# A change to a kernel

A Trainium2 kernel in raw Bass. Each change is traced through the code before it is run; then its result is given, and at the end why.

## The inputs

The reference program's inputs, by name, type and shape:

~~~text
x: float32 [8192, 64]
adj: int32 [8192, 8192]
L0_gnn_entity_embs: float32 [8192, 64]
L0_gnn_W: float32 [64, 64]
L0_gnn_a: float32 [128, 1]
L1_gnn_W: float32 [2, 64, 64]
L1_gnn_lin_w: float32 [2, 128, 32]
L1_gnn_lin_b: float32 [2, 32]
L1_gnn_attn: float32 [2, 32, 1]
L1_gnn_mlp_w: float32 [192, 64]
L1_gnn_mlp_b: float32 [64]
~~~

## The kernel

This version passes the check below. Parts that the changes do not touch are left out, as marked.

~~~python
from contextlib import ExitStack
import concourse.bass as bass
from concourse import mybir
ALU = mybir.AluOpType
ACT = mybir.ActivationFunctionType
F32 = mybir.dt.float32
BF16 = mybir.dt.bfloat16
FP8 = mybir.dt.float8e4
I32 = mybir.dt.int32
U8 = mybir.dt.uint8
ONE8 = 56
AX = mybir.AxisListType.X
P = 128
N = 8192
C = 64
HID = 32
CE = C + 1
NT = N // P
# ... lines 19 to 25 stand in the diff
NLAYER = 3
ALPHA = 0.2
# ... lines 28 to 54 stand in the diff
        at.setdefault(u * T_UNITS // UNITS, []).append(u)
    return at
UNIT_AT = unit_slots()
UNIT_AT_0 = {(u + 1) * T_UNITS // UNITS: [u] for u in range(UNITS)}
def build(nc, x, adj, ent, W0, a0, W12, lin_w, lin_b, attn, mlp_w, mlp_b, out):
    with ExitStack() as ctx:
        def sb(name, shape, dt=F32):
            return ctx.enter_context(nc.sbuf_tensor(name, shape, dt))
        def ps(name, shape, dt=F32):
            return ctx.enter_context(nc.psum_tensor(name, shape, dt))
        def sem(name):
            return ctx.enter_context(nc.semaphore(name))
        mask_d = nc.dram_tensor("mask_d", [NB, CH, P, RT * CW], U8).ap()
        uv_d = nc.dram_tensor("uv_d", [NLAYER, 2, N], F32).ap()
        xy_d = nc.dram_tensor("xy_d", [2, N, 2 * C], F32).ap()
        mask = sb("mask", [P, 2, CH, RT, CW], U8)
# ... lines 71 to 78 stand in the diff
        z = sb("z", [P, RT, C])
# ... lines 80 to 90 stand in the diff
        pw = sb("pw", [P, RT, CH])
        w4 = sb("w4", [P, RT])
        ns = sb("ns", [P, RT])
        nm = sb("nm", [P, RT])
# ... lines 95 to 97 left out
        mrow = sb("mrow", [3, 2, BI], BF16)
        rden = sb("rden", [P, RT])
        mom = sb("mom", [P, RT])
        mom2 = sb("mom2", [P, RT])
# ... lines 102 to 108 stand in the diff
        att = sb("att", [C, 2, HID])
        lbx = sb("lbx", [HID, 2, CE])
        attc = sb("attc", [HID, 2, 2])
        wld = xin[0:C, 0:NLAYER, 0:C]
        junk = sb("junk", [P, 2, CW], U8)
        ident = sb("ident", [P, P])
        identb = sb("identb", [P, P], BF16)
# ... lines 116 to 122 stand in the diff
        miscAb = miscA[:, :].bitcast(BF16)
        s_w = sem("weights_landed")
        s_zero = sem("memsets_done")
        s_const = sem("constants_done")
        s_wt = sem("w_turned")
# ... lines 128 to 138 stand in the diff
        s_fsum = sem("feature_sum_done")
        s_fsume = sem("feature_sum_out")
        s_start = sem("layer_start_done")
        s_stage = [sem(f"adjacency_landed{i}") for i in range(RT)]
        s_mask = sem("mask_unit_made")
        s_unit = sem("unit_minimum_done")
        s_mload = [sem(f"mask_loaded{i}") for i in range(2 * CH)]
# ... lines 146 to 154 stand in the diff
        s_startseq = sem("layer_start_steps")
        s_headseq = sem("head_steps")
        s_tailseq = [sem(f"tail_steps{l}") for l in range(NLAYER)]
# ... lines 158 to 163 stand in the diff
        s_ex = sem("tail_exp_done")
        s_mom = sem("variance_done")
# ... lines 166 to 169 left out
        s_om = sem("next_products")
        s_oe = sem("next_products_out")
# ... lines 172 to 174 left out
        s_rstd2 = sem("last_rstd_done")
        s_fin = sem("result_done")
# ... lines 177 to 184 stand in the diff
            body(2, 0, True, True)
            with eng.Fori(0, (NB - 4) // 2) as k:
                body(2 * k + 3, 1, True, True)
                body(2 * k + 4, 0, True, True)
            body(NB - 1, 1, False, True)
        adj_v = adj.rearrange("(b r p) (c w) -> b c r p w", r=RT, p=P, w=CW)
        x_v = x.rearrange("(b r p) c -> b p r c", r=RT, p=P)
        ent_v = ent.rearrange("(b r p) c -> b p r c", r=RT, p=P)
# ... lines 193 to 196 left out
        def _(sp):
            n_w = 0
            def w_load(dst, src):
                sp.dma_start(dst, src).then_inc(s_w, 16)
            sp.wait_ge(s_zero, 4)
            w_load(wld[:, 0, :], W0)
            w_load(wld[:, 1:3, :], W12.rearrange("l f g -> f l g"))
            w_load(wcat[0:C, 0:2, 0:C], W12.rearrange("l f g -> f l g"))
            w_load(wcat[0:C, :, C + 2:WC], mlp_w.rearrange("(l f) g -> f l g", l=NLAYER))
            w_load(wcat[C:CE, 0, C + 2:WC], mlp_b.rearrange("(o g) -> o g", o=1))
            with nc.allow_non_contiguous_dma(reason="a few hundred weights"):
# ... lines 208 to 210 left out
                for l in range(2):
                    w_load(att[:, l, :], attn[l].rearrange("h o -> o h").broadcast_to([C, HID]))
# ... lines 213 to 218 stand in the diff
            def xin_load(l, b):
                if l == 0:
                    sp.dma_start(xin[:, :, 0:C], x_v[b]).then_inc(s_xin, 16)
                else:
                    sp.dma_start(xin[:, :, :], xy_v[l - 1, b]).then_inc(s_xin, 16)
            def xin_free(l, b):
                if isinstance(b, int) and b == 0 and l != 1:
                    return
                if l < 2:
                    sp.wait_ge(s_x1, 16 * blk(l, b))
                else:
                    sp.wait_ge(s_mom2, b)
            def units(l, b, par):
                for u in range(UNITS):
                    c, r = divmod(u, RT)
                    if l == 0:
                        if not (isinstance(b, int) and b == 0 and c == 0):
                            sp.wait_ge(s_mask, blk(0, b) * UNITS + u - RT + 1)
                        sp.dma_start(stage[:, r, :], adj_v[b, c, r]).then_inc(s_stage[r], 16)
                        if r == RT - 1 and c > 0:
                            store(b, c - 1, par)
                    elif r == 0:
                        sp.dma_start(mask[:, par, c, :, :].rearrange("p r w -> p (r w)"),
# ... lines 242 to 244 left out
            def store(b, c, par):
                sp.wait_ge(s_mask, (b * CH + c + 1) * RT)
                sp.dma_start(mask_d[b, c], mask[:, par, c, :, :].rearrange("p r w -> p (r w)")).then_inc(
                    s_mst[par * CH + c], 16)
# ... lines 249 to 269 stand in the diff
                def body(b, par, head, tail):
                    if tail:
                        xin_free(l, b - 1)
# ... lines 273 to 290 stand in the diff
        def _(pool):
            for n, (m, v) in enumerate((
                    (wcat[:, :, :], 0.0), (wt[:, :, :], 0.0), (lbx[:, :, :], 0.0), (attc[:, :, :], 0.0),
                    (half[:, :], -0.5), (ones[:, :], 1.0), (ones3[:, :], 1.0), (ht[C:CE, :], 1.0),
                    (feat[:, :, :, C:CE], 1.0), (identb[:, :], 0.0), (nbig[:, :], 0.0), (ident[:, :], 0.0))):
                nc.gpsimd.memset(m, v).then_inc(s_zero, 1)
                pool.wait_ge(s_zero, n + 1)
# ... lines 298 to 314 stand in the diff
                    pool.wait_ge(s_mom2, b + 1)
                    nc.gpsimd.tensor_tensor(rstd[:, :], mom2[:, :], half[:, :], ALU.pow).then_inc(s_rstd2, 1)
                    pool.wait_ge(s_fin, b + 1)
                    nc.gpsimd.dma_start(out_v[b], pj[:, :, :]).then_inc(s_out, 16)
            for l in range(NLAYER):
                with pool.Fori(0, NB) as b:
                    tail(l, b)
        @block.scalar
        def _(act):
# ... lines 324 to 374 stand in the diff
                nc.scalar.activation(e[:, :, :], e[:, :, :], ACT.Exp).then_inc(s_ex, 1)
            def columns_out(l, b):
# ... lines 377 to 394 stand in the diff
                        elif not (isinstance(b, int) and b == 0 and l == 0):
                            act.wait_ge(s_y, blk(l, b))
# ... lines 397 to 407 stand in the diff
                if t == T_EXP:
                    tail_exp(l, b)
# ... lines 410 to 439 stand in the diff
            pe.wait_ge(s_const, 3)
            pe.wait_ge(s_w, 16 * 14)
            pe.wait_ge(s_setup, SEQ_SETUP)
            for l in range(NLAYER):
# ... lines 444 to 504 stand in the diff
                    for r in range(RT):
                        mm = nc.tensor.transpose(miscA[:, r * CE:(r + 1) * CE], acc_s[:, r * P:(r + 1) * P],
                                                 ident[0:CE, 0:CE])
                    mm.then_inc(s_gt, 1)
                if t == T_HT:
                    for r in range(RT):
# ... lines 511 to 517 stand in the diff
                                pe.wait_ge(s_oe, 4 * blk(l, b))
                        else:
                            pe.wait_ge(s_oe, 4 * blk(l, b) + 1)
                        for r in range(2):
                            mm = nc.tensor.matmul(miscB[:, r * WC:(r + 1) * WC],
# ... lines 523 to 537 stand in the diff
                    mm = nc.tensor.matmul(miscB[:, 0:CE], ones[:, :], feat[:, l % 2, j, :], start=(j == 0),
# ... lines 539 to 561 stand in the diff
        @block.vector
        def _(dve):
            dv = nc.vector
            def step(ins, seq, n):
                ins.then_inc(seq, 1)
                dve.wait_ge(seq, n)
            dve.wait_ge(s_w, 16 * 14)
            for l in range(2):
                for s in range(2):
# ... lines 571 to 582 stand in the diff
                if l > 0 and r == 0:
                    landed = 16 * ((b - par) // 2 + 1) if isinstance(b, int) else 8 * (b - par) + 16
                    dve.wait_ge(s_mload[par * CH + c], 16 * (l - 1) * (NB // 2) + landed)
                    dv.memset(st[:, 8 + c:9 + c], 0.0)
                dv.tensor_tensor_reduce(out=junk[:, u % 2, :], in0=mask[:, par, c, r, :], in1=vw[:, c * CW:(c + 1) * CW],
                                        scale=1.0, scalar=2.0, op0=ALU.add, op1=ALU.min,
                                        accum_out=pw[:, r, c:c + 1]).then_inc(s_unit, 1)
            def head(l, b, par):
                at = blk(l, b) * SEQ_HEAD
                dve.wait_ge(s_unit, (blk(l, b) + 1) * UNITS)
                step(dv.tensor_reduce(w4[:, :], pw[:, :, :], AX, ALU.min), s_headseq, at + 1)
                step(dv.tensor_scalar(emp[:, par, :], w4[:, :], 1.0, None, ALU.is_ge), s_headseq, at + 2)
                step(dv.scalar_tensor_tensor(ns[:, :], w4[:, :], st[:, 4:5], nuv[:, bass.ds(b * RT, RT)], ALU.mult,
# ... lines 596 to 602 stand in the diff
                step(dv.tensor_copy(parts[:, :, 0], nm[:, :]), s_headseq, at + 6)
                step(dv.tensor_tensor(r1[:, :], nm[:, :], parts[:, :, 0], ALU.subtract), s_headseq, at + 7)
                step(dv.tensor_copy(parts[:, :, 1], r1[:, :]), s_headseq, at + 8)
                step(dv.tensor_tensor(nm[:, :], r1[:, :], parts[:, :, 1], ALU.subtract), s_headseq, at + 9)
                dv.tensor_copy(parts[:, :, 2], nm[:, :]).then_inc(s_split, 1)
            def spread(a):
                return a.rearrange("p (r o) -> p r o", o=1).broadcast_to([P, RT, C])
            def row_sums_to_means(src, seq, at):
                step(dv.tensor_reduce(mom[:, :], src, AX, ALU.add), seq, at + 1)
                step(dv.tensor_scalar(mom[:, :], mom[:, :], 1.0 / C, None, ALU.mult), seq, at + 2)
            def variances(src):
                for r in range(RT):
                    ins = dv.tensor_tensor_reduce(out=z[:, r, :], in0=src[:, r, :], in1=src[:, r, :], scale=1.0 / C,
                                                  scalar=EPS, op0=ALU.mult, op1=ALU.add, accum_out=mom2[:, r:r + 1])
                return ins
            def tail_aggregate(l, b, par):
                seq, at = s_tailseq[l], b * SEQ_TAIL[l]
                dve.wait_ge(s_gt, blk(l, b) + 1)
                dve.wait_ge(s_fsume, l + 1)
                for r in range(RT):
                    ins = dv.scalar_tensor_tensor(g[:, r, :], fsum[:, :], emp[:, par, r:r + 1],
                                                  miscA[:, r * CE:(r + 1) * CE], ALU.mult, ALU.add)
                step(ins, seq, at + 1)
                step(dv.reciprocal(rden[:, :], g[:, :, C]), seq, at + 2)
                step(dv.tensor_tensor(z[:, :, :], g[:, :, 0:C], spread(rden[:, :]), ALU.mult), seq, at + 3)
                dve.wait_ge(s_xin, 16 * (blk(l, b) + 1))
                if l == 0:
                    step(dv.tensor_tensor(z[:, :, :], z[:, :, :], xin[:, :, 0:C], ALU.add), seq, at + 4)
                if not (l == 0 and isinstance(b, int) and b == 0):
                    dve.wait_ge(s_htt, blk(l, b))
                dv.tensor_scalar(hn[:, :, :], z[:, :, :], 0.0, -1.0, ALU.max, ALU.add)
                dv.tensor_scalar(e[:, :, :], z[:, :, :], 0.0, None, ALU.min).then_inc(s_ga, 1)
            def tail_features(l, b):
                seq, at = s_tailseq[l], b * SEQ_TAIL[l] + (4 if l == 0 else 3)
                dve.wait_ge(s_ex, blk(l, b) + 1)
                step(dv.tensor_tensor(hn[:, :, :], hn[:, :, :], e[:, :, :], ALU.add), seq, at + 1)
                if l == 0:
                    step(dv.tensor_tensor(hn[:, :, :], hn[:, :, :], xin[:, :, 0:C], ALU.add), seq, at + 2)
                    row_sums_to_means(hn[:, :, :], seq, at + 2)
                    step(dv.tensor_tensor(hn[:, :, :], hn[:, :, :], spread(mom[:, :]), ALU.subtract), seq, at + 5)
                    variances(hn).then_inc(s_mom, 1)
                else:
                    step(dv.tensor_scalar(z[:, :, :], xin[:, :, 0:C], ALPHA, None, ALU.mult), seq, at + 2)
                    dv.scalar_tensor_tensor(hn[:, :, :], hn[:, :, :], 1.0 - ALPHA, z[:, :, :], ALU.mult,
                                            ALU.add).then_inc(s_h, 1)
            def tail_norm(b):
                dve.wait_ge(s_rstd, b + 1)
                dv.tensor_tensor(hn[:, :, :], hn[:, :, :], spread(rstd[:, :]), ALU.mult).then_inc(s_h, 1)
            def tail_output(l, b):
                dve.wait_ge(s_oe, 4 * blk(l, b) + 2)
                yb = xin[:, :, C:2 * C]
                if l == 0:
                    dve.wait_ge(s_h, blk(l, b) + 1)
                    dv.tensor_copy(xin[:, :, 0:C], hn[:, :, :])
                    dv.tensor_tensor(yb, hn[:, :, :], pj[:, :, :], ALU.add).then_inc(s_y, 1)
                elif l == 1:
                    dv.tensor_tensor(yb, yb, pj[:, :, :], ALU.add).then_inc(s_y, 1)
                else:
                    seq, at = s_tailseq[l], b * SEQ_TAIL[l] + 5
                    step(dv.tensor_tensor(pj[:, :, :], yb, pj[:, :, :], ALU.add), seq, at + 1)
                    row_sums_to_means(pj[:, :, :], seq, at + 1)
                    step(dv.tensor_tensor(pj[:, :, :], pj[:, :, :], spread(mom[:, :]), ALU.subtract), seq, at + 4)
                    variances(pj).then_inc(s_mom2, 1)
            def tail_result(b):
                dve.wait_ge(s_rstd2, b + 1)
                dv.tensor_tensor(pj[:, :, :], pj[:, :, :], spread(rstd[:, :]), ALU.mult).then_inc(s_fin, 1)
            def tail_step(l, b, par, t):
                if t == T_A:
                    tail_aggregate(l, b, par)
                if t == T_B:
                    tail_features(l, b)
                if t == T_C and l == 0:
                    tail_norm(b)
                if t == T_Y:
# ... lines 677 to 689 stand in the diff
                dve.wait_ge(s_vb, 16 * (l + 1))
                step(dv.tensor_reduce(st[:, 0:1], vw[:, :], AX, ALU.max), s_startseq, at + 1)
                step(dv.tensor_reduce(st[:, 1:2], vw[:, :], AX, ALU.min), s_startseq, at + 2)
                step(dv.tensor_tensor(st[:, 2:3], st[:, 1:2], st[:, 0:1], ALU.subtract), s_startseq, at + 3)
                step(dv.tensor_scalar(st[:, 2:3], st[:, 2:3], 1.001, -1e-30, ALU.mult, ALU.add), s_startseq, at + 4)
                step(dv.reciprocal(st[:, 3:4], st[:, 2:3]), s_startseq, at + 5)
                step(dv.tensor_scalar(st[:, 4:5], st[:, 2:3], -1.0, None, ALU.mult), s_startseq, at + 6)
# ... lines 697 to 707 stand in the diff
                    if l * NB * UNITS + u > 1:
# ... lines 709 to 719 stand in the diff
                            if l == 0:
                                for u in range(UNITS + 1):
                                    if t == u * T_UNITS // UNITS:
# ... lines 723 to 726 left out
                                        else:
                                            dv.memset(st[:, 8:9], 0.0)
                                        if u > 0:
                                            unit_min(l, b + 1, 1 - par, u - 1)
                            else:
                                for u in UNIT_AT.get(t, []):
# ... lines 733 to 740 stand in the diff
def kernel(**inputs):
    import numpy as _np
# ... lines 743 to 755 left out
~~~

## The check

Each version is built for the chip and then run in the instruction-level simulator with its race detector on. The run must end, and the outputs must be finite and agree with the reference within bounds. A version can fail by a data race, a semaphore race, a deadlock, NaN or inf, wrong values, a read of memory that it has not written, or a refusal by the build. The simulator fills memory that was never written with NaN and refuses most reads of bytes that still belong to an earlier tile.

## Change 1, to the kernel above

~~~diff
--- before.py
+++ after.py
@@ -19,7 +19,6 @@
 BI = 512
 RT = BI // P
 NB = N // BI
-PAIRS = NT // 2
 CH = 4
 CW = N // CH
 UNITS = CH * RT
@@ -28,27 +27,32 @@
 BIG = 9.0e15
 EPS = 1e-5
 TS = 4
-ZS = 2
+ES = 4
+LAG = 2
+ON_ACT = (frozenset(j for j in range(NT) if j % 5 in (1, 3)), frozenset(), frozenset())
 WC = 2 * C + 2
 SEQ_SETUP = 4
-SEQ_START = 8
+SEQ_PREP = 4
+SEQ_START = 10
 SEQ_HEAD = 9
 SEQ_TAIL = (9, 5, 9)
-T_EVAC = 3
-T_TURN = 4
-T_A = 5
-T_EXP = 7
-T_B = 8
-T_C = 10
-T_HT = 12
-T_HTE = 13
-T_OUT = 14
-T_OUTE = 15
-T_Y = 17
-T_D = 19
-T_UNITS = 24
-T_HEAD = 25
-T_HEADT = 27
+T_EVAC = 6
+T_TURN = 8
+T_A = 10
+T_EXP = 14
+T_B = 17
+T_C = 20
+T_HT = 24
+T_HTE = 26
+T_OUT = 28
+T_OUTE = 30
+T_Y = 35
+T_D = 39
+T_UNITS = 48
+T_HEAD = 50
+T_HEADT = 53
+T_ROWS = 55
+T_UA = 58
 def unit_slots():
     at = {}
     for u in range(UNITS):
@@ -71,8 +75,10 @@
         stage = sb("stage", [P, RT, CW], I32)
         vw = sb("vw", [P, N])
         feat = sb("feat", [P, 2, NT, CE])
-        score = sb("score", [P, TS, 2, BI])
+        prob = sb("prob", [P, TS, BI])
         ub = sb("ub", [P, 2, BI])
+        cb = sb("cb", [P, 2, BI])
+        ua = sb("ua", [P, 2, BI])
         xin = sb("xin", [P, RT, 2 * C])
         acc_s = sb("acc_s", [CE, BI])
         g = sb("g", [P, RT, CE])
@@ -80,11 +86,13 @@
         e = sb("e", [P, RT, C])
         hn = sb("hn", [P, RT, C])
         ht = sb("ht", [CE, BI])
-        uvrow = sb("uvrow", [2, BI])
+        uvrow = sb("uvrow", [2 * RT, P])
+        uvrow0 = z[0:NT, :, :].rearrange("t r c -> t (r c)").rearrange("t (s p) -> t s p", s=2)
+        vu = sb("vu", [P, 2, RT])
         pj = sb("pj", [P, RT, C])
-        v8col = sb("v8col", [P, 2, NT])
-        v2col = sb("v2col", [P, 2, NT])
-        ucol = sb("ucol", [P, 2, NT])
+        v8col = sb("v8col", [P, NT])
+        v2col = sb("v2col", [P, NT])
+        vucol = sb("vucol", [P, 2, 2, NT])
         nuv = sb("nuv", [P, NT])
         st = sb("st", [P, 16])
         fsum = sb("fsum", [P, CE])
@@ -102,7 +110,8 @@
         half = sb("half", [P, RT])
         rstd = sb("rstd", [P, RT])
         wcat = sb("wcat", [CE, NLAYER, WC])
-        wuv0 = sb("wuv0", [CE, 2])
+        w0row = sb("w0row", [P, 2, C])
+        q0 = e[0:C, :, :].rearrange("f r c -> f (r c)").rearrange("f (s p) -> f s p", s=2)
         wt = sb("wt", [C, NLAYER, CE])
         q = sb("q", [C, NLAYER, 2])
         lin = sb("lin", [C, 2, 2, HID])
@@ -116,7 +125,7 @@
         nbig = sb("nbig", [P, P], BF16)
         ones = sb("ones", [P, P])
         ones3 = sb("ones3", [3, P], BF16)
-        zps = ps("zps", [P, ZS, 2, BI])
+        eps = ps("eps", [P, ES, BI])
         acc = ps("acc", [P, 2, BI])
         miscA = ps("miscA", [P, BI])
         miscB = ps("miscB", [P, BI])
@@ -128,11 +137,13 @@
         s_wte = sem("w_turned_out")
         s_wuv = sem("wuv_done")
         s_wcat = sem("wcat_done")
-        s_pin = [sem("prep_ent_landed"), sem("prep_x_landed")]
-        s_ptr = sem("prep_turned")
+        s_x0 = sem("x_landed")
+        s_q0 = sem("a_spread")
+        s_w0 = sem("w0row_done")
+        s_w0e = sem("w0row_out")
+        s_prep = sem("prep_steps")
+        s_pt = sem("prep_turned")
         s_pte = sem("prep_turned_out")
-        s_pmm = sem("prep_products")
-        s_pout = sem("prep_products_out")
         s_feat0 = sem("entity_features_landed")
         s_vb = sem("v_rows_landed")
         s_uvst = sem("uv_rows_stored")
@@ -146,9 +157,10 @@
         s_mst = [sem(f"mask_stored{i}") for i in range(2 * CH)]
         s_ub = [sem("ub_landed0"), sem("ub_landed1")]
         s_xin = sem("xin_landed")
-        s_z = sem("z_built")
-        s_lr = sem("leaky_done")
-        s_add = sem("scores_done")
+        s_prime = sem("banks_primed")
+        s_fill = sem("scores_started_by_dve")
+        s_filla = sem("scores_started_by_act")
+        s_z = sem("scores_masked")
         s_p = sem("probs_done")
         s_main = sem("probs_used")
         s_setup = sem("setup_steps")
@@ -158,6 +170,9 @@
         s_split = sem("maxima_split")
         s_mt = sem("maxima_turned")
         s_mte = sem("maxima_rows_out")
+        s_cb = sem("maxima_spread")
+        s_cbe = sem("maxima_spread_out")
+        s_ua = sem("ua_done")
         s_acce = sem("sums_out")
         s_gt = sem("sums_turned")
         s_ga = sem("tail_a_done")
@@ -177,8 +192,15 @@
         s_out = sem("result_stored")
         def blk(l, b):
             return l * NB + b
-        def pair(l, b, t):
-            return (l * NB + b) * PAIRS + t
+        def tile(l, b, j):
+            return (l * NB + b) * NT + j
+        def started(l, b, j, on_act):
+            def some(k, n):
+                return sum((i in ON_ACT[k]) == on_act for i in range(n))
+            return NB * sum(some(k, NT) for k in range(l)) + b * some(l, NT) + some(l, j + 1)
+        def ub_count(l, b, par):
+            in_layer = 16 * ((b - par) // 2 + 1) if isinstance(b, int) else 8 * (b - par) + 16
+            return 16 * l * (NB // 2) + in_layer
         def blocks(eng, body):
             body(0, 0, True, False)
             body(1, 1, True, True)
@@ -213,6 +235,7 @@
                     w_load(lbx[:, l, C:CE], lin_b[l].rearrange("(h o) -> h o", o=1))
                     w_load(attc[:, l, 1:2], attn[l])
             sp.dma_start(feat[:, 0, :, 0:C], ent.rearrange("(t p) c -> p t c", p=P)).then_inc(s_feat0, 16)
+            sp.dma_start(feat[:, 1, :, 0:C], x.rearrange("(t p) c -> p t c", p=P)).then_inc(s_x0, 16)
             def ub_load(l, b, par):
                 sp.dma_start(ub[:, par, :], uv_d[l, 1:2, bass.ds(b * BI, BI)].broadcast_to([P, BI])).then_inc(
                     s_ub[par], 16)
@@ -249,21 +272,14 @@
             for l in range(NLAYER):
                 if l == 0:
                     units(0, 0, 0)
-                    def rows(b):
-                        for s, (dst, src) in enumerate(((g[:, :, 0:C], ent_v), (z[:, :, :], x_v))):
-                            sp.dma_start(dst, src[b]).then_inc(s_pin[s], 16)
-                    rows(0)
-                    with sp.Fori(1, NB) as b:
-                        sp.wait_ge(s_ptr, 2 * b)
-                        rows(b)
-                    sp.wait_ge(s_uvst, 16 * 2 * NB)
+                    sp.wait_ge(s_uvst, 32)
                 else:
-                    sp.wait_ge(s_z, pair(l, 0, 0))
+                    sp.wait_ge(s_z, tile(l, 0, 0))
                     if l == 1:
                         for i in range(2 * CH):
                             sp.wait_ge(s_mst[i], 16 * NB // 2)
                     units(l, 0, 0)
-                    sp.wait_ge(s_uvst, 16 * (2 * NB + NB * l))
+                    sp.wait_ge(s_uvst, 32 * (1 + NB * l))
                     sp.wait_ge(s_x1, 16 * NB * l)
                 sp.dma_start(vw[:, :], uv_d[l, 0:1, :].broadcast_to([P, N])).then_inc(s_vb, 16)
                 ub_load(l, 0, 0)
@@ -273,18 +289,16 @@
                         xin_load(l, b - 1)
                     if head:
                         first = isinstance(b, int) and b == 0
-                        if l > 0 and not first:
-                            sp.wait_ge(s_z, pair(l, b, 0))
+                        if not (l == 0 and first):
+                            sp.wait_ge(s_z, tile(l, b, 0))
+                        ub_load(l, b + 1, 1 - par)
                         units(l, b + 1, 1 - par)
-                        if not (l == 0 and first):
-                            sp.wait_ge(s_lr, pair(l, b, 0))
-                        ub_load(l, b + 1, 1 - par)
                 blocks(sp, body)
                 xin_free(l, NB - 1)
                 xin_load(l, NB - 1)
             for i in range(2 * CH):
                 sp.wait_ge(s_mst[i], 16 * NB // 2)
-            sp.wait_ge(s_uvst, 16 * 4 * NB)
+            sp.wait_ge(s_uvst, 32 * (1 + 2 * NB))
             sp.wait_ge(s_x1, 16 * 2 * NB)
             sp.wait_ge(s_out, 16 * NB)
         @block.gpsimd
@@ -298,17 +312,19 @@
             for m, v in ((ident, 1.0), (identb, 1.0), (nbig, -BIG)):
                 nc.gpsimd.affine_select(out=m[:, :], in_=m[:, :], compare_op=ALU.not_equal, fill=v, base=0,
                                         pattern=[[-1, P]], channel_multiplier=1).then_inc(s_const, 1)
-            with pool.Fori(0, NB) as b:
-                for s in range(2):
-                    pool.wait_ge(s_pout, 2 * b + s + 1)
-                    nc.gpsimd.dma_start(uv_d[0, s:s + 1, bass.ds(b * BI, BI)], score[0:1, 0, s, :]).then_inc(s_uvst, 16)
+            pool.wait_ge(s_pte, 1)
+            for s in range(2):
+                nc.gpsimd.dma_start(uv_d[0, s].rearrange("(t p) -> t p", p=P), uvrow0[:, s, :]).then_inc(s_uvst, 16)
             def tail(l, b):
                 if l == 0:
                     pool.wait_ge(s_mom, blk(l, b) + 1)
                     nc.gpsimd.tensor_tensor(rstd[:, :], mom2[:, :], half[:, :], ALU.pow).then_inc(s_rstd, 1)
                 if l < 2:
                     pool.wait_ge(s_oe, 4 * blk(l, b) + 4)
-                    nc.gpsimd.dma_start(uv_d[l + 1, :, bass.ds(b * BI, BI)], uvrow[:, :]).then_inc(s_uvst, 16)
+                    for s in range(2):
+                        nc.gpsimd.dma_start(
+                            uv_d[l + 1, s, bass.ds(b * BI, BI)].rearrange("(r p) -> r p", p=P),
+                            uvrow[s * RT:(s + 1) * RT, :]).then_inc(s_uvst, 16)
                     pool.wait_ge(s_y, blk(l, b) + 1)
                     nc.gpsimd.dma_start(xy_v[l, b], xin[:, :, :]).then_inc(s_x1, 16)
                 else:
@@ -324,51 +340,32 @@
             for l in range(NLAYER):
                 act.wait_ge(s_wt, l + 1)
                 nc.scalar.activation(wt[:, l, 0:C], miscA[0:C, 0:C], ACT.Copy).then_inc(s_wte, 1)
-            for l in range(NLAYER):
-                act.wait_ge(s_wuv, l + 1)
-                dst = wuv0[:, :] if l == 0 else wcat[:, l - 1, C:C + 2]
-                nc.scalar.activation(dst, miscA[0:CE, 0:2], ACT.Copy).then_inc(s_wcat, 1)
-            def first_scores(b):
-                for s in range(2):
-                    act.wait_ge(s_ptr, 2 * b + s + 1)
-                    nc.scalar.activation(ht[0:C, :], miscA[0:C, :], ACT.Copy).then_inc(s_pte, 1)
-                    act.wait_ge(s_pmm, 2 * b + s + 1)
-                    if s == 0:
-                        nc.scalar.activation(v8col[:, 0, bass.ds(b * RT, RT)], miscA[:, 0:RT], ACT.Copy,
-                                             scale=1.0 - ALPHA)
-                        nc.scalar.activation(v2col[:, 0, bass.ds(b * RT, RT)], miscA[:, 0:RT], ACT.Copy,
-                                             scale=ALPHA)
-                    else:
-                        nc.scalar.activation(ucol[:, 0, bass.ds(b * RT, RT)], miscA[:, 0:RT], ACT.Copy)
-                    if not (isinstance(b, int) and b == 0):
-                        act.wait_ge(s_uvst, 32 * b)
-                    nc.scalar.activation(score[0:1, 0, s, :], miscB[0:1, :], ACT.Copy).then_inc(s_pout, 1)
-            first_scores(0)
-            with act.Fori(1, NB) as b:
-                first_scores(b)
-            def leaky(l, b, t, par):
-                g_ = pair(l, b, t)
-                if not (l == 0 and isinstance(b, int) and b == 0 and t < TS):
-                    act.wait_ge(s_main, g_ - TS + 1)
-                if t == 0:
+            for l in range(1, NLAYER):
+                act.wait_ge(s_wuv, l)
+                nc.scalar.activation(wcat[:, l - 1, C:C + 2], miscA[0:CE, 0:2], ACT.Copy).then_inc(s_wcat, 1)
+            act.wait_ge(s_w0, 1)
+            nc.scalar.activation(w0row[:, :, :], miscB[:, 0:2 * C].rearrange("p (s c) -> p s c", s=2),
+                                 ACT.Copy).then_inc(s_w0e, 1)
+            act.wait_ge(s_pt, 1)
+            nc.scalar.activation(uvrow0, miscA[0:NT, 0:2 * P].rearrange("t (s p) -> t s p", s=2),
+                                 ACT.Copy).then_inc(s_pte, 1)
+            def start_scores(l, b, j, par):
+                if not (l == 0 and isinstance(b, int) and b == 0 and j < ES):
+                    act.wait_ge(s_p, tile(l, b, j) - ES + 1)
+                elif j == min(ON_ACT[l]):
+                    act.wait_ge(s_prime, 1)
+                if j == min(ON_ACT[l]):
                     act.wait_ge(s_ub[par], ub_count(l, b, par))
-                for jj in range(2):
-                    j = 2 * t + jj
-                    ins = nc.scalar.activation(score[:, t % TS, jj, :], ub[:, par, :], ACT.Relu,
-                                               bias=v8col[:, l % 2, j:j + 1], scale=1.0 - ALPHA)
-                ins.then_inc(s_lr, 1)
-            def ub_count(l, b, par):
-                return 16 * (l * (NB // 2)) + (16 * ((b - par) // 2 + 1) if isinstance(b, int) else
-                                               8 * (b - par) + 16)
-            def probs(l, b, t):
-                act.wait_ge(s_add, pair(l, b, t) + 1)
-                for jj in range(2):
-                    j = 2 * t + jj
-                    sc = score[:, t % TS, jj, :]
-                    ins = nc.scalar.activation(sc, sc, ACT.Exp, bias=v2col[:, l % 2, j:j + 1])
-                ins.then_inc(s_p, 1)
+                nc.scalar.activation(eps[:, j % ES, :], ub[:, par, :], ACT.Relu, bias=v8col[:, j:j + 1],
+                                     scale=1.0 - ALPHA).then_inc(s_filla, 1)
+            def probs(l, b, j):
+                if not (l == 0 and isinstance(b, int) and b == 0 and j < TS):
+                    act.wait_ge(s_main, tile(l, b, j) - TS + 1)
+                act.wait_ge(s_z, tile(l, b, j) + 1)
+                nc.scalar.activation(prob[:, j % TS, :], eps[:, j % ES, :], ACT.Exp,
+                                     bias=v2col[:, j:j + 1]).then_inc(s_p, 1)
             def sums_out(l, b, par):
-                act.wait_ge(s_main, pair(l, b, PAIRS))
+                act.wait_ge(s_main, tile(l, b, NT))
                 nc.scalar.activation(acc_s[:, :], acc[0:CE, par, :], ACT.Copy).then_inc(s_acce, 1)
             def tail_exp(l, b):
                 act.wait_ge(s_ga, blk(l, b) + 1)
@@ -377,18 +374,16 @@
                 act.wait_ge(s_htt, blk(l, b) + 1)
                 nc.scalar.activation(ht[0:C, :], miscA[0:C, :], ACT.Copy).then_inc(s_hte, 1)
             def products_out(l, b, i):
-                n = 4 * blk(l, b) + i + 1
-                act.wait_ge(s_om, n)
+                act.wait_ge(s_om, 4 * blk(l, b) + i + 1)
                 if i < 2:
                     v = miscB[:, 0:2 * WC].rearrange("p (r w) -> p r w", w=WC)
                     if l < 2:
                         d = (l + 1) % 2
                         nc.scalar.activation(feat[:, d, bass.ds(b * RT + 2 * i, 2), 0:C], v[:, :, 0:C], ACT.Copy)
-                        nc.scalar.activation(v8col[:, d, bass.ds(b * RT + 2 * i, 2)], v[:, :, C], ACT.Copy,
-                                             scale=1.0 - ALPHA)
-                        nc.scalar.activation(v2col[:, d, bass.ds(b * RT + 2 * i, 2)], v[:, :, C], ACT.Copy,
-                                             scale=ALPHA)
-                        nc.scalar.activation(ucol[:, d, bass.ds(b * RT + 2 * i, 2)], v[:, :, C + 1], ACT.Copy)
+                        nc.scalar.activation(vucol[:, d, :, bass.ds(b * RT + 2 * i, 2)].rearrange("p s r -> p r s"),
+                                             v[:, :, C:C + 2], ACT.Copy)
+                        nc.scalar.activation(vu[:, :, 2 * i:2 * i + 2].rearrange("p s r -> p r s"),
+                                             v[:, :, C:C + 2], ACT.Copy)
                     if i == 0:
                         if l == 2 and not (isinstance(b, int) and b == 0):
                             act.wait_ge(s_out, 16 * b)
@@ -397,11 +392,14 @@
                     nc.scalar.activation(pj[:, 2 * i:2 * i + 2, :], v[:, :, C + 2:WC], ACT.Copy).then_inc(
                         s_oe, 3 if l == 2 and i == 1 else 1)
                 elif l < 2:
-                    act.wait_ge(s_uvst, 16 * (2 * NB + blk(l, b)))
-                    nc.scalar.activation(uvrow[:, :], miscB[0:2, :], ACT.Copy).then_inc(s_oe, 2)
+                    act.wait_ge(s_uvst, 32 * (1 + blk(l, b)))
+                    nc.scalar.activation(uvrow[:, :], miscB[0:2 * RT, 0:P], ACT.Copy).then_inc(s_oe, 2)
             def maxima_out(l, b, par):
                 act.wait_ge(s_mt, blk(l, b) + 1)
                 nc.scalar.activation(mrow[:, par, :], miscAb[0:3, 0:BI], ACT.Copy).then_inc(s_mte, 1)
+            def rows_out(l, b, par):
+                act.wait_ge(s_cb, blk(l, b) + 1)
+                nc.scalar.activation(cb[:, par, :], miscA[:, :], ACT.Copy).then_inc(s_cbe, 1)
             def tail_step(l, b, par, t):
                 if t == T_EVAC:
                     sums_out(l, b, par)
@@ -410,30 +408,30 @@
                 if t == T_HTE:
                     columns_out(l, b)
                 for i in range(3 if l < 2 else 2):
-                    if t == T_OUTE + i:
+                    if t == T_OUTE + 2 * i:
                         products_out(l, b, i)
             for l in range(NLAYER):
                 act.wait_ge(s_fsum, l + 1)
                 nc.scalar.activation(fsum[:, :], miscB[:, 0:CE], ACT.Copy).then_inc(s_fsume, 1)
                 maxima_out(l, 0, 0)
-                leaky(l, 0, 0, 0)
+                rows_out(l, 0, 0)
                 def body(b, par, head, tail):
-                    for t in range(PAIRS):
+                    for t in range(NT):
+                        if t in ON_ACT[l]:
+                            start_scores(l, b, t, par)
                         if t > 0:
                             probs(l, b, t - 1)
                         elif tail:
-                            probs(l, b - 1, PAIRS - 1)
+                            probs(l, b - 1, NT - 1)
                         if tail:
                             tail_step(l, b - 1, 1 - par, t)
                         if head and t == T_HEADT:
                             maxima_out(l, b + 1, 1 - par)
-                        if t + 1 < PAIRS:
-                            leaky(l, b, t + 1, par)
-                        elif head:
-                            leaky(l, b + 1, 0, 1 - par)
+                        if head and t == T_ROWS:
+                            rows_out(l, b + 1, 1 - par)
                 blocks(act, body)
-                probs(l, NB - 1, PAIRS - 1)
-                for t in range(PAIRS):
+                probs(l, NB - 1, NT - 1)
+                for t in range(NT):
                     tail_step(l, NB - 1, 1, t)
         @block.tensor
         def _(pe):
@@ -444,61 +442,56 @@
                 if l:
                     pe.wait_ge(s_wte, l)
                 nc.tensor.transpose(miscA[0:C, 0:C], wld[:, l, :], ident[0:C, 0:C]).then_inc(s_wt, 1)
+            for i in range(ES):
+                for r in range(RT):
+                    mm = nc.tensor.matmul(eps[:, i, r * P:(r + 1) * P], identb[:, :], identb[:, :], start=(r == 0),
+                                          stop=(r == RT - 1), skip_group_check=True)
+            mm.then_inc(s_prime, 1)
             pe.wait_ge(s_wte, NLAYER)
-            for l in range(NLAYER):
-                if l:
-                    pe.wait_ge(s_wcat, l)
-                mm = nc.tensor.matmul(miscA[0:CE, 0:2], wt[:, l, :], q[:, l, :], start=True, stop=(l == 0))
-                if l:
-                    mm = nc.tensor.matmul(miscA[0:CE, 0:2], lbx[:, l - 1, :], attc[:, l - 1, :], start=False,
-                                          stop=True)
-                mm.then_inc(s_wuv, 1)
-            pe.wait_ge(s_wcat, NLAYER)
-            for b in range(NB):
-                for s in range(2):
-                    src = g if s == 0 else z
-                    if b or s:
-                        pe.wait_ge(s_pout, 2 * b + s)
-                    pe.wait_ge(s_pin[s], 16 * b + 16)
-                    for r in range(RT):
-                        mm = nc.tensor.transpose(miscA[0:C, r * P:(r + 1) * P], src[:, r, 0:C], ident[:, :])
-                    mm.then_inc(s_ptr, 1)
-                    pe.wait_ge(s_pte, 2 * b + s + 1)
-                    for r in range(RT):
-                        nc.tensor.matmul(miscA[:, r:r + 1], ht[:, r * P:(r + 1) * P], wuv0[:, s:s + 1],
-                                         start=True, stop=True)
-                    nc.tensor.matmul(miscB[0:1, :], wuv0[:, s:s + 1], ht[:, :], start=True,
-                                     stop=True).then_inc(s_pmm, 1)
-            def build_z(l, b, t, par):
-                g_ = pair(l, b, t)
-                if not (l == 0 and isinstance(b, int) and b == 0 and t < ZS):
-                    pe.wait_ge(s_add, g_ - ZS + 1)
-                if t == 0:
-                    pe.wait_ge(s_mte, blk(l, b) + 1)
-                for jj in range(2):
-                    j = 2 * t + jj
-                    zt = zps[:, t % ZS, jj, :]
-                    c, o = divmod(j * P, CW)
-                    nc.tensor.matmul(zt, ones3[:, :], mrow[:, par, :], start=True, stop=False)
-                    for r in range(RT):
-                        mm = nc.tensor.matmul(zt[:, r * P:(r + 1) * P], mask[:, par, c, r, o:o + P].bitcast(FP8), nbig[:, :],
-                                              start=False, stop=(r == RT - 1))
+            for l in range(1, NLAYER):
+                if l > 1:
+                    pe.wait_ge(s_wcat, l - 1)
+                nc.tensor.matmul(miscA[0:CE, 0:2], wt[:, l, :], q[:, l, :], start=True, stop=False)
+                nc.tensor.matmul(miscA[0:CE, 0:2], lbx[:, l - 1, :], attc[:, l - 1, :], start=False,
+                                 stop=True).then_inc(s_wuv, 1)
+            pe.wait_ge(s_q0, 1)
+            for s in range(2):
+                mm = nc.tensor.matmul(miscB[:, s * C:(s + 1) * C], q0[:, s, :], wt[:, 0, 0:C], start=True, stop=True)
+            mm.then_inc(s_w0, 1)
+            pe.wait_ge(s_wcat, 2)
+            pe.wait_ge(s_prep, SEQ_PREP)
+            for s in range(2):
+                mm = nc.tensor.transpose(miscA[0:NT, s * P:(s + 1) * P], vucol[:, 0, s, :], ident[:, :])
+            mm.then_inc(s_pt, 1)
+            def wait_started(l, b, j):
+                on_act = j in ON_ACT[l]
+                pe.wait_ge(s_filla if on_act else s_fill, started(l, b, j, on_act))
+            def mask_scores(l, b, j, par):
+                on_act = j in ON_ACT[l]
+                et = eps[:, j % ES, :]
+                c, o = divmod(j * P, CW)
+                if on_act:
+                    nc.tensor.matmul(et, ones3[:, :], mrow[:, par, :], start=False, stop=False,
+                                     skip_group_check=True)
+                for r in range(RT):
+                    mm = nc.tensor.matmul(et[:, r * P:(r + 1) * P], mask[:, par, c, r, o:o + P].bitcast(FP8),
+                                          nbig[:, :], start=False, stop=(r == RT - 1), skip_group_check=True)
                 mm.then_inc(s_z, 1)
-            def main(l, b, t, par):
-                pe.wait_ge(s_p, pair(l, b, t) + 1)
-                if t == 0:
+            def main(l, b, j, par):
+                pe.wait_ge(s_p, tile(l, b, j) + 1)
+                if j == 0:
                     if not (l == 0 and isinstance(b, int) and b < 2):
                         pe.wait_ge(s_acce, blk(l, b) - 1)
-                for jj in range(2):
-                    j = 2 * t + jj
-                    mm = nc.tensor.matmul(acc[0:CE, par, :], feat[:, l % 2, j, :], score[:, t % TS, jj, :],
-                                          start=(j == 0), stop=(j == NT - 1))
-                mm.then_inc(s_main, 1)
+                nc.tensor.matmul(acc[0:CE, par, :], feat[:, l % 2, j, :], prob[:, j % TS, :],
+                                 start=(j == 0), stop=(j == NT - 1)).then_inc(s_main, 1)
             def turn_maxima(l, b):
                 pe.wait_ge(s_split, blk(l, b) + 1)
                 for r in range(RT):
                     mm = nc.tensor.transpose(miscAb[0:3, r * P:(r + 1) * P], parts[:, r, 0:3], identb[:, :])
                 mm.then_inc(s_mt, 1)
+            def spread_maxima(l, b, par):
+                pe.wait_ge(s_mte, blk(l, b) + 1)
+                nc.tensor.matmul(miscA[:, :], ones3[:, :], mrow[:, par, :], start=True, stop=True).then_inc(s_cb, 1)
             def tail_step(l, b, t):
                 if t == T_TURN:
                     pe.wait_ge(s_acce, blk(l, b) + 1)
@@ -511,7 +504,7 @@
                         mm = nc.tensor.transpose(miscA[0:C, r * P:(r + 1) * P], hn[:, r, :], ident[:, :])
                     mm.then_inc(s_htt, 1)
                 for i in range(2):
-                    if t == T_OUT + i:
+                    if t == T_OUT + 2 * i:
                         if i == 0:
                             pe.wait_ge(s_hte, blk(l, b) + 1)
                             if not (l == 0 and isinstance(b, int) and b == 0):
@@ -523,15 +516,14 @@
                                                   ht[:, (2 * i + r) * P:(2 * i + r + 1) * P], wcat[:, l, :],
                                                   start=True, stop=True)
                         mm.then_inc(s_om, 3 if l == 2 and i == 1 else 1)
-                if t == T_OUT + 2 and l < 2:
+                if t == T_OUT + 4 and l < 2:
                     pe.wait_ge(s_oe, 4 * blk(l, b) + 2)
-                    if True:
-                        nc.tensor.matmul(miscB[0:2, :], wcat[:, l, C:C + 2], ht[:, :], start=True,
-                                         stop=True).then_inc(s_om, 2)
+                    nc.tensor.transpose(miscB[0:2 * RT, 0:P], vu[:, :, :].rearrange("p s r -> p (s r)"),
+                                        ident[:, :]).then_inc(s_om, 2)
             for l in range(NLAYER):
                 if l == 0:
                     pe.wait_ge(s_feat0, 16)
-                    pe.wait_ge(s_pout, 2 * NB)
+                    pe.wait_ge(s_w0e, 1)
                 else:
                     pe.wait_ge(s_oe, 4 * blk(l, 0))
                 for j in range(NT):
@@ -539,23 +531,27 @@
                                           stop=(j == NT - 1))
                 mm.then_inc(s_fsum, 1)
                 turn_maxima(l, 0)
+                spread_maxima(l, 0, 0)
                 def body(b, par, head, tail):
-                    for t in range(PAIRS):
+                    for t in range(NT):
                         if tail and t == T_HT:
                             pe.wait_ge(s_h, blk(l, b))
-                        build_z(l, b, t, par)
-                        if t >= 2:
-                            main(l, b, t - 2, par)
+                        wait_started(l, b, t)
+                        if t >= LAG:
+                            main(l, b, t - LAG, par)
                         elif tail:
-                            main(l, b - 1, PAIRS - 2 + t, 1 - par)
+                            main(l, b - 1, NT - LAG + t, 1 - par)
+                        mask_scores(l, b, t, par)
                         if tail:
                             tail_step(l, b - 1, t)
                         if head and t == T_HEADT:
                             turn_maxima(l, b + 1)
+                        if head and t == T_ROWS:
+                            spread_maxima(l, b + 1, 1 - par)
                 blocks(pe, body)
-                main(l, NB - 1, PAIRS - 2, 1)
-                main(l, NB - 1, PAIRS - 1, 1)
-                for t in range(PAIRS):
+                for t in range(NT - LAG, NT):
+                    main(l, NB - 1, t, 1)
+                for t in range(NT):
                     if t == T_HT:
                         pe.wait_ge(s_h, blk(l, NB))
                     tail_step(l, NB - 1, t)
@@ -571,12 +567,16 @@
                     dv.tensor_tensor_reduce(out=acc_s[0:C, (2 * l + s) * HID:(2 * l + s + 1) * HID], in0=lin[:, l, s, :], in1=att[:, l, :], scale=1.0,
                                             scalar=0.0, op0=ALU.mult, op1=ALU.add,
                                             accum_out=q[:, l + 1, 1 - s:2 - s]).then_inc(s_setup, 1)
+            dve.wait_ge(s_zero, 12)
+            for s in range(2):
+                ins = dv.tensor_scalar(q0[:, s, :], ones[0:C, :], q[:, 0, s:s + 1], None, ALU.mult)
+            ins.then_inc(s_q0, 1)
             def make_mask(b, par, u):
                 c, r = divmod(u, RT)
                 dve.wait_ge(s_stage[r], 16 * (b * CH + c + 1))
                 if not (isinstance(b, int) and b < 2) and r == 0:
                     dve.wait_ge(s_mst[par * CH + c], 8 * (b - par))
-                    dve.wait_ge(s_z, pair(0, b - 1, 0))
+                    dve.wait_ge(s_z, tile(0, b - 1, 0))
                 dv.tensor_scalar(mask[:, par, c, r, :], stage[:, r, :], 0, ONE8, ALU.is_le, ALU.mult).then_inc(s_mask, 1)
             def unit_min(l, b, par, u):
                 c, r = divmod(u, RT)
@@ -596,7 +596,7 @@
                                              ALU.add), s_headseq, at + 3)
                 step(dv.scalar_tensor_tensor(nm[:, :], ns[:, :], ALPHA, ns[:, :], ALU.mult, ALU.min),
                      s_headseq, at + 4)
-                step(dv.scalar_tensor_tensor(nm[:, :], ucol[:, l % 2, bass.ds(b * RT, RT)], ALPHA, nm[:, :],
+                step(dv.scalar_tensor_tensor(nm[:, :], vucol[:, l % 2, 1, bass.ds(b * RT, RT)], ALPHA, nm[:, :],
                                              ALU.mult, ALU.add), s_headseq, at + 5)
                 if not (l == 0 and isinstance(b, int) and b == 0):
                     dve.wait_ge(s_mt, blk(l, b))
@@ -677,13 +677,34 @@
                     tail_output(l, b)
                 if t == T_D and l == 2:
                     tail_result(b)
-            def add(l, b, t):
-                dve.wait_ge(s_z, pair(l, b, t) + 1)
-                dve.wait_ge(s_lr, pair(l, b, t) + 1)
-                sc = score[:, t % TS, :, :]
-                dv.tensor_tensor(sc, sc, zps[:, t % ZS, :, :], ALU.add).then_inc(s_add, 1)
+            def start_scores(l, b, j, par):
+                if not (l == 0 and isinstance(b, int) and b == 0 and j < ES):
+                    dve.wait_ge(s_p, tile(l, b, j) - ES + 1)
+                elif j == 0:
+                    dve.wait_ge(s_prime, 1)
+                dv.scalar_tensor_tensor(eps[:, j % ES, :], ua[:, par, :], v8col[:, j:j + 1], cb[:, par, :],
+                                        ALU.add, ALU.max).then_inc(s_fill, 1)
+            def add_u(l, b, par):
+                dve.wait_ge(s_cbe, blk(l, b) + 1)
+                dve.wait_ge(s_ub[par], ub_count(l, b, par))
+                dv.scalar_tensor_tensor(ua[:, par, :], ub[:, par, :], 1.0 - ALPHA, cb[:, par, :], ALU.mult,
+                                        ALU.add).then_inc(s_ua, 1)
             for l in range(NLAYER):
                 if l == 0:
+                    dve.wait_ge(s_w0e, 1)
+                    dve.wait_ge(s_feat0, 16)
+                    for s in range(2):
+                        if s == 1:
+                            dve.wait_ge(s_x0, 16)
+                        w = w0row[:, s, :].rearrange("p (o c) -> p o c", o=1).broadcast_to([P, NT // 4, C])
+                        for k in range(4):
+                            pr = vw[:, k * (NT // 4) * C:(k + 1) * (NT // 4) * C].rearrange(
+                                "p (t c) -> p t c", c=C)
+                            src = feat[:, s, k * (NT // 4):(k + 1) * (NT // 4), 0:C]
+                            ins = dv.tensor_tensor(pr, src, w, ALU.mult)
+                        step(ins, s_prep, 2 * s + 1)
+                        step(dv.tensor_reduce(vucol[:, 0, s, :], vw[:, 0:NT * C].rearrange("p (t c) -> p t c", c=C),
+                                              AX, ALU.add), s_prep, 2 * s + 2)
                     for u in range(UNITS):
                         make_mask(0, 0, u)
                 at = SEQ_START * l
@@ -697,11 +718,15 @@
                 step(dv.tensor_scalar(vw[:, :], vw[:, :], st[:, 0:1], st[:, 3:4], ALU.subtract, ALU.mult),
                      s_startseq, at + 7)
                 if l == 0:
-                    dve.wait_ge(s_pout, 2 * NB)
+                    dve.wait_ge(s_prep, SEQ_PREP)
                 else:
                     dve.wait_ge(s_oe, 4 * blk(l, 0))
-                step(dv.tensor_scalar(nuv[:, :], ucol[:, l % 2, :], st[:, 0:1], -1.0, ALU.add, ALU.mult),
+                step(dv.tensor_scalar(nuv[:, :], vucol[:, l % 2, 1, :], st[:, 0:1], -1.0, ALU.add, ALU.mult),
                      s_startseq, at + 8)
+                step(dv.tensor_scalar(v8col[:, :], vucol[:, l % 2, 0, :], 1.0 - ALPHA, None, ALU.mult),
+                     s_startseq, at + 9)
+                step(dv.tensor_scalar(v2col[:, :], vucol[:, l % 2, 0, :], ALPHA, None, ALU.mult),
+                     s_startseq, at + 10)
                 if l == 0:
                     dve.wait_ge(s_mask, UNITS)
                 for u in range(UNITS):
@@ -709,11 +734,15 @@
                         dve.wait_ge(s_unit, blk(l, 0) * UNITS + u - 1)
                     unit_min(l, 0, 0, u)
                 head(l, 0, 0)
+                add_u(l, 0, 0)
                 def body(b, par, head_, tail_):
-                    for t in range(PAIRS):
+                    for t in range(NT):
                         for u in (UNIT_AT_0 if l == 0 else UNIT_AT).get(t, []) if head_ else []:
                             dve.wait_ge(s_unit, blk(l, b + 1) * UNITS + u - 1)
-                        add(l, b, t)
+                        if t == 0:
+                            dve.wait_ge(s_ua, blk(l, b) + 1)
+                        if t not in ON_ACT[l]:
+                            start_scores(l, b, t, par)
                         if tail_:
                             tail_step(l, b - 1, 1 - par, t)
                         if head_:
@@ -733,8 +762,10 @@
                                     unit_min(l, b + 1, 1 - par, u)
                             if t == T_HEAD:
                                 head(l, b + 1, 1 - par)
+                            if t == T_UA:
+                                add_u(l, b + 1, 1 - par)
                 blocks(dve, body)
-                for t in range(PAIRS):
+                for t in range(NT):
                     tail_step(l, NB - 1, 1, t)
 _INS = ["x", "adj", "L0_gnn_entity_embs", "L0_gnn_W", "L0_gnn_a", "L1_gnn_W", "L1_gnn_lin_w", "L1_gnn_lin_b",
         "L1_gnn_attn", "L1_gnn_mlp_w", "L1_gnn_mlp_b"]
~~~

### Trace

1. Hunks, in order.
- Constants: `PAIRS`, `ZS` go; `ES = 4`, `LAG = 2`, `ON_ACT`, `SEQ_PREP = 4`, `SEQ_START = 10`; time slots now count 64 tiles.
- SBUF: `score` becomes `prob` [P,4,512]; new `cb`, `ua`, `vu`, `vucol`, `w0row`; `uvrow` [8,128]; `uvrow0` aliases `z`, `q0` aliases `e`.
- PSUM: `zps` becomes `eps` [P,4,512].
- Semaphores: prep set replaced; `s_prime`, `s_fill`, `s_filla`, `s_cb`, `s_cbe`, `s_ua` added; helpers `tile`, `started`, `ub_count`.
- SP: x loads into `feat[:, 1]`; new `s_uvst` counts; `ub_load` moves behind `s_z`.
- Pool: two stores from `uvrow0`, two per block from `uvrow`.
- ACT: `w0row`, `uvrow0`, `start_scores`, `probs`, `rows_out`.
- PE: priming, `miscB` products, `mask_scores`, `spread_maxima`, transpose of `vu`.
- DVE: `q0`, prep into `vw`/`vucol`, `v8col`/`v2col`, `start_scores`, `add_u`.

2. Space. PSUM is 4 + 2 + 1 + 1 = 8 banks. Per partition `score` (16 KiB) becomes `prob` (8 KiB), `cb` and `ua` add 8 KiB, `w0row` adds 512 B, `uvrow` shrinks by 1.5 KiB. The total does not grow.

3. Do PE matmuls add onto values that DVE or ACT wrote in `eps`? The Trainium skill, PSUM — Partial Sum Buffer, states that engine writes leave the written-bits alone, that a first matmul clears them over the bank, and that a later matmul adds where the bit is set. Priming uses `start=(r == 0)`, then writes columns 128..511 without start, so all 512 columns of each bank end with bits set. No later matmul into `eps` has `start=True`. The seed survives.

4. Arithmetic. ACT tiles: relu(0.8u + 0.8v), plus `mrow` by matmul. DVE tiles: max(0.8u + cb + 0.8v, cb) = cb + relu(0.8u + 0.8v). With `bias=v2col` both equal the old sum.

5. Slot `eps[:, j % ES]`. The writer waits `s_p >= tile - 3`, the Exp of tile j−4; tiles 0..3 wait `s_prime` at j = 0 (DVE) and j = 1 (ACT). PE waits `started(...)`: layer 0 has 26 ACT tiles and 38 DVE tiles; for b = 0, j = 2 gives `s_fill >= 2`, j = 3 gives `s_filla >= 2`; layer 1, j = 0 gives 16·38 + 1 = 609. `probs` waits `s_z >= tile + 1` and `s_main >= tile - 3`. PE runs main(t−2) before mask_scores(t); main(t−2) needs probs(t−2), issued by ACT at step t−1 after start_scores(t−1), which needs probs(t−5). No cycle forms.

6. `s_uvst`. Prep gives 32, each block 32: final 32·33 matches the SP wait. ACT waits 32·(1 + blk) before rewriting `uvrow`, so the next pair cannot be in flight at a waited multiple. `uvrow0` in `z`: DVE's first later write to `z` follows `s_vb`, which follows `s_uvst >= 32`. The `vw` load follows the prep reduces through `s_prep`, `s_pt`, `s_pte`, `s_uvst`.

7. `ub`. The load for b+1 waits `s_z >= tile(l, b, 0)`. Those matmuls waited for ACT's last start of block b−1 (j = 63) and for DVE fills that follow `dve.wait_ge(s_ua, ...)`, which covers `add_u(b-1)`. Closed by that wait.

8. `v8col`, `v2col` now have one buffer. DVE rewrites them at layer start after `s_oe >= 4 * blk(l, 0)`; ACT raises that in the epilogue, after `probs(l, NB - 1, NT - 1)`, and `s_main` waits in `sums_out` confirm its completion. ACT reads the new values after `s_mt` and `s_z`, both downstream of `s_startseq`.

9. `miscA` in setup. The wuv matmuls follow `s_wte >= 3`; the `vucol` transposes follow `s_wcat >= 2`. `turn_maxima(0, 0)` waits `s_split`, downstream of `s_vb` and so of `s_pte`. `spread_maxima` waits `s_mte`, after ACT's read of `miscAb`. In the loop, T_HT = 24 is read at 26, T_HEADT = 53, T_ROWS = 55. Does `T_TURN` of the next step overwrite `miscA` before `rows_out` reads it? It waits `s_acce`, raised by a later ACT instruction, with `s_p` waits between. `turn_maxima` at 53 follows DVE's `tail_aggregate` read through `s_split`. At the first turn of a new layer, `s_oe` covers `columns_out`.

10. `miscB` in setup. PE writes columns 0:128, ACT reads after `s_w0`, the feature sum waits `s_w0e`. The second matmul's `start=True` clears bits only; the first result stays. `q0` reads `q[:, 0, :]`; the lines that load it are left out, and `dve.wait_ge(s_w, 16 * 14)` precedes the read. `ones` is covered by `s_zero >= 12`. `q0` against the later write of `e`: PE's read completes at `s_w0`, ordered before DVE via `s_w0e`.

11. Removed waits on `wcat`. `pe.wait_ge(s_wcat, 2)` stands before any `wcat` read. `s_wuv` counts 1, 2 match ACT's waits.

12. `feat[:, 1]`. The x load is issued after `sp.wait_ge(s_zero, 4)`; the fourth memset is `attc`. The ninth writes `feat[:, :, :, C:CE]`, column 64 only, while the load writes columns 0:64: disjoint bytes. DVE reads after `s_x0`; ACT overwrites `feat[:, 1]` in layer 0 tails, long after `s_prep >= 4` by the chain of step 6.

13. `vu`. ACT writes it before the `pj` copy that raises `s_oe`; PE waits `s_oe >= 4·blk + 2`. The next block's write waits `s_om >= 4·blk + 1`, which includes the transpose's 2. Rows s·4 + r match the pool's slices. The transpose writes `miscB[0:8, 0:128]` fp32; the next T_OUT waits `s_oe >= 4·blk`.

14. `cb`, `ua`, `mrow`. `add_u` at 58 waits `s_cbe`; `start_scores` reads after `s_ua`. ACT rewrites `cb[:, 1 - par]` at 55 of block b; the last readers are DVE fills of block b−1, ordered through `s_fill`, `s_z` and `probs`. DVE rewrites `ua[:, 1 - par]` on its own engine after waits on `s_p` that follow those fills. At a layer start `cb[:, 0]` was last read in block 14. PE reads `mrow[:, par]` after its `s_mte` wait.

15. The epilogue. `tail_output` at 35 waits `s_oe >= 4·blk + 2`, raised at ACT step 32. `head` at 50 waits all 16 units; in layer 0 the last `unit_min` is at t = 48. SP's units for b+1 start after `s_z`, ahead of DVE's t = 0 `make_mask`, which follows fill 0; the wait is for block b−1's last tile only, so nothing blocks.

16. Operands. DVE `start_scores` writes fp32 to PSUM from two SBUF tensors starting at partition 0; ACT reads and writes fp32 PSUM; no GpSimd or DMA touches PSUM. DVE prep reads `feat[:, s, ..., 0:C]` and `vw[:, 0:4096]`, both written first. `vucol[:, 1]` is written for all 64 tiles before layer 1.

17. Weighing. No count mismatch, cycle or unwritten read was found. The riskiest new access is PE accumulating onto engine-written `eps`, closed by the priming loop with `s_prime` and by `wait_started`; next are reuses of `miscA` that rest on transitive ordering, where a data race would be the likeliest failure. The forecast is a pass.

Verdict before the run: it passes the check (chance of passing: 66 in 100).

### Result

The version passed the check.

## Why change 1 passed

A near version failed with a data race:

~~~text
PsumBankConflict: PSUM bank conflict (core 0): Activation READ(miscA) and the earlier PE WRITE(miscA) both use PSUM bank 6, partitions 0-31, and nothing orders them: the earlier instruction is PE instruction #27 and engine Activation is only synchronized with PE instructions through #26.
Prior Instruction I-6249 :  PE Matmult wait:S[prep_steps]>=4 out=[dt.float32@miscA_set+128:[[512, 64], [1, 128]]] in=[dt.float32@ident_set:[[128, 128], [1, 128]], dt.float32@vucol_set+64:[[256, 128], [1, 64]]] start_tensor_calc=True stop_tensor_calc=True is_transpose=True tile_size=(128, 64) tile_position=(0, 0)  update:S[prep_turned]++1
[cut]
~~~

From that version to this one (the hunks that bear on the fault; one other is left out):

~~~diff
--- before.py
+++ after.py
@@ -313,6 +313,6 @@
                 nc.gpsimd.affine_select(out=m[:, :], in_=m[:, :], compare_op=ALU.not_equal, fill=v, base=0,
                                         pattern=[[-1, P]], channel_multiplier=1).then_inc(s_const, 1)
+            pool.wait_ge(s_pte, 1)
             for s in range(2):
-                pool.wait_ge(s_pte, s + 1)
                 nc.gpsimd.dma_start(uv_d[0, s].rearrange("(t p) -> t p", p=P), uvrow0[:, s, :]).then_inc(s_uvst, 16)
             def tail(l, b):
@@ -347,7 +347,7 @@
             nc.scalar.activation(w0row[:, :, :], miscB[:, 0:2 * C].rearrange("p (s c) -> p s c", s=2),
                                  ACT.Copy).then_inc(s_w0e, 1)
-            for s in range(2):
-                act.wait_ge(s_pt, s + 1)
-                nc.scalar.activation(uvrow0[:, s, :], miscA[0:NT, s * P:(s + 1) * P], ACT.Copy).then_inc(s_pte, 1)
+            act.wait_ge(s_pt, 1)
+            nc.scalar.activation(uvrow0, miscA[0:NT, 0:2 * P].rearrange("t (s p) -> t s p", s=2),
+                                 ACT.Copy).then_inc(s_pte, 1)
             def start_scores(l, b, j, par):
                 if not (l == 0 and isinstance(b, int) and b == 0 and j < ES):
@@ -460,10 +460,13 @@
             mm.then_inc(s_w0, 1)
             pe.wait_ge(s_wcat, 2)
+            pe.wait_ge(s_prep, SEQ_PREP)
             for s in range(2):
-                pe.wait_ge(s_prep, SEQ_PREP)
-                nc.tensor.transpose(miscA[0:NT, s * P:(s + 1) * P], vucol[:, 0, s, :], ident[:, :]).then_inc(s_pt, 1)
+                mm = nc.tensor.transpose(miscA[0:NT, s * P:(s + 1) * P], vucol[:, 0, s, :], ident[:, :])
+            mm.then_inc(s_pt, 1)
+            def wait_started(l, b, j):
+                on_act = j in ON_ACT[l]
+                pe.wait_ge(s_filla if on_act else s_fill, started(l, b, j, on_act))
             def mask_scores(l, b, j, par):
                 on_act = j in ON_ACT[l]
-                pe.wait_ge(s_filla if on_act else s_fill, started(l, b, j, on_act))
                 et = eps[:, j % ES, :]
                 c, o = divmod(j * P, CW)
~~~

The weak place was the new prep step in `miscA`. PE turns both halves of `vucol[:, 0]` into `miscA[0:NT, s * P:(s + 1) * P]`: columns 0:128 and 128:256 of one [P, 512] fp32 tile, which is one PSUM bank. In this version the increment sits on the last transpose only (`mm.then_inc(s_pt, 1)` after the loop), and ACT waits `act.wait_ge(s_pt, 1)` before a single copy of `miscA[0:NT, 0:2 * P]`. Both writes are complete before the read.

The near version raised `s_pt` on each transpose, and ACT read each half after `act.wait_ge(s_pt, s + 1)`. The message names the PE side: I-6249, PE instruction #27, writing `miscA_set+128` from `vucol_set+64`, the s = 1 transpose. ACT was synchronized only through #26, the s = 0 transpose (3 weight transposes, 16 priming matmuls, 4 wuv matmuls and 2 `miscB` products come before it), so the read is the copy of columns 0:128 after `s_pt >= 1`; the second copy waits `s_pt >= 2`, which covers #27.

The rule: two engines may not use the same bank and quadrant without ordering, even at disjoint columns. The message reports such a pair by bank and partitions, and the rule is stated in the Trainium skill, PSUM — Partial Sum Buffer, which reports a collision error and wrong reads on trn2. The pool's `pool.wait_ge(s_pte, 1)` matches the single copy. The pass comes from the simulator; the chip was not run.

The trace in hindsight. Steps 5 to 9, the recount of waits on `eps`, `ub` and `miscA`, decided the forecast. The trace never tested the riskiest spot: step 9 orders the `vucol` transposes only against earlier users of `miscA`, and step 6 cites `s_pt` only as a link in a chain. Neither notes that both halves share one bank and that one increment after the loop closes it. Step 17 ranked `eps` first and `miscA` second. Step 10 rested on left-out lines for `q[:, 0, :]`. The run settles, for the simulator only, the transitive orderings on `miscA` and the accumulation onto engine-written `eps`.

To carry over. When a change makes PE write several column ranges of one PSUM bank that ACT or DVE then reads, check that the reader's wait covers every PE write into that bank and quadrant that can overlap the read, not only the write of the columns it reads.
